# A change to a kernel

A Trainium2 kernel in Tile for eight cores. Each change is traced through the code before it is run; then its result is given, and at the end why.

## The inputs

The reference program's inputs, by name, type and shape, before any split over the cores:

~~~text
x: bfloat16 [2, 128, 64, 64]
L0_conv_gn_w: bfloat16 [128]
L0_conv_gn_b: bfloat16 [128]
L0_conv_w_qkv: bfloat16 [384, 128]
L0_conv_b_qkv: bfloat16 [384]
L0_conv_w_proj: bfloat16 [128, 128]
L0_conv_b_proj: bfloat16 [128]
L1_ffn_sigma: bfloat16 [16]
L1_ffn_phi: bfloat16 [4096, 16]
L1_ffn_M_u: bfloat16 [4, 3, 128, 128]
L1_ffn_M_phi_plus: bfloat16 [4, 16, 128, 128]
L1_ffn_M_phi_minus: bfloat16 [4, 16, 128, 128]
L1_ffn_log_weights: bfloat16 [4]
L1_ffn_gumbel: bfloat16 [4]
~~~

## The kernel

This version passes the check below.

~~~python
import numpy as np
import ml_dtypes
import concourse.bass as bass
from concourse import mybir
BF = mybir.dt.bfloat16
F32 = mybir.dt.float32
U32 = mybir.dt.uint32
AF = mybir.ActivationFunctionType
OP = mybir.AluOpType
GROUP = [list(range(8))]
def input_shard_spec():
    return {}
def _tables():
    bf = ml_dtypes.bfloat16
    tb = {}
    dh, h, w = 64, 64, 64
    inv = 1.0 / 10000.0 ** (np.arange(0, dh, 2, dtype=np.float32) / dh)
    fh = np.arange(h, dtype=np.float32)[:, None] * inv[None, :]
    fh_ = np.broadcast_to(fh[:, None, :], (h, w, 32))
    fw_ = np.broadcast_to(fh[None, :, :], (h, w, 32))
    fr = np.concatenate([fh_, fw_], axis=-1).reshape(h * w, dh)
    tb["cos"] = np.repeat(np.cos(fr), 2, axis=1).T.astype(bf)
    tb["sin"] = np.repeat(np.sin(fr), 2, axis=1).T.astype(bf)
    ident = np.eye(128)
    R = np.zeros((128, 128))
    for j in range(64):
        R[2 * j, 2 * j + 1] = -1
        R[2 * j + 1, 2 * j] = 1
    J = np.zeros((128, 128))
    for p in range(64):
        J[p, 64 + p] = -1
        J[64 + p, p] = 1
    E32 = np.zeros((128, 32))
    I64 = np.zeros((128, 64))
    for q in range(128):
        x = q % 32
        E32[q, 15 - x // 2 + 16 * (x % 2)] = 1
        I64[q, q % 64] = 1
    tb["mats"] = np.concatenate([ident, R.T, J.T, E32, I64], axis=1).astype(bf)
    g = np.zeros((128, 128), np.float32)
    for c in range(128):
        g[c, (c // 4) * 4:(c // 4) * 4 + 4] = 0.25
    tb["gmat"] = g
    f = np.arange(32)
    th = 2 * np.pi * (f[:, None] + 0.5) * np.arange(33)[None, :] / 64
    dft = np.stack([np.cos(th), -np.sin(th)], -1)
    tb["dft"] = np.stack([dft[4 * r:4 * r + 4, :32].transpose(1, 0, 2).reshape(256) for r in range(8)]).astype(bf)
    idf = []
    for r in range(8):
        a = np.stack([np.cos(th), -np.sin(th)], 0)[:, :, 4 * r:4 * r + 4] / 32
        idf.append(np.repeat(a.reshape(2, 1, 128), 64, axis=1).reshape(128, 128))
    tb["idft"] = np.stack(idf).astype(np.float32).astype(bf)
    cm = np.zeros((8, 32, 2, 4, 2))
    for r in range(8):
        for half in range(2):
            t = th[4 * r:4 * r + 4, 1:33] if half == 0 else th[4 * r:4 * r + 4, 0:32]
            cm[r, :, half, :, 0] = np.cos(t).T
            cm[r, :, half, :, 1] = -np.sin(t).T
        cm[r, 31, 0] = 0
    tb["cm"] = cm.reshape(8, 32, 16).astype(bf)
    sel = np.zeros((8, 32, 32, 2))
    for r in range(1, 8):
        sel[r, 30, 4 * r - 1, 0] = 1
        sel[r, 31, 4 * r - 1, 1] = 1
    tb["sel"] = sel.reshape(8, 32, 64).astype(bf)
    m = np.zeros((4, 4096))
    for i, fr_ in enumerate((1, 2, 4, 8)):
        m[i, :4096 // fr_] = 1
    tb["mask"] = m.astype(bf)
    return tb
def kernel(tc, ins, outs):
    nc = tc.nc
    out = outs[0]
    tb = {k: nc.inline_tensor(v, name="tb_" + k) for k, v in _tables().items()}
    xin = ins["x"]
    V, S, G, T_, Y = nc.vector, nc.scalar, nc.gpsimd, nc.tensor, nc.sync
    SC = float(1.0 / np.sqrt(32.0))
    pid = nc.sync.partition_id()
    PADF = 128
    DEN_LO, DEN_HI, VAR_LO = 2.0 ** -40, 2.0 ** 60, 1e-3
    dsk = nc.dram_tensor("dsk", [2, PADF + 128 * 128], BF)
    with tc.sbuf_pool(name="cst", bufs=1) as cst, \
         tc.sbuf_pool(name="big", bufs=4) as big, \
         tc.sbuf_pool(name="kvp", bufs=1) as kvp, \
         tc.sbuf_pool(name="wk", bufs=1) as wk, \
         tc.sbuf_pool(name="rot", bufs=2) as rot, \
         tc.sbuf_pool(name="pp", bufs=4) as pp, \
         tc.psum_pool(name="ps", bufs=2) as psS, \
         tc.psum_pool(name="pm", bufs=2) as psM, \
         tc.psum_pool(name="pa", bufs=1) as psA:
        def stile():
            return psS.tile([128, 1024], F32, name="S")
        def pm(shape=None, dt=F32):
            return psM.tile(shape or [128, 512], dt, name="pm")
        pcv = pm
        x_sb, xo_raw = [], []
        mats = cst.tile([128, 480], BF, name="mats")
        gmat = cst.tile([128, 128], F32, name="gmat")
        wq = cst.tile([128, 3, 128], BF, name="wq")
        wp = cst.tile([128, 128], BF, name="wp")
        vecs = cst.tile([128, 6], BF, name="vecs")
        xf = [xin[b].rearrange("c h w -> c (h w)") for b in range(2)]
        x0 = big.tile([128, 4096], BF, name="b8")
        for c in range(8):
            (Y if c % 2 == 0 else S).dma_start(out=x0[:, c * 512:(c + 1) * 512], in_=xf[0][:, c * 512:(c + 1) * 512])
        S.dma_start(out=mats[:], in_=tb["mats"][:, :])
        S.dma_start(out=wq[:], in_=ins["L0_conv_w_qkv"].rearrange("(t o) c -> o t c", o=128))
        S.dma_start(out=gmat[:], in_=tb["gmat"][:, :])
        S.dma_start(out=vecs[:, 0:1], in_=ins["L0_conv_gn_w"].rearrange("(c o) -> c o", o=1))
        S.dma_start(out=vecs[:, 1:2], in_=ins["L0_conv_gn_b"].rearrange("(c o) -> c o", o=1))
        S.dma_start(out=vecs[:, 2:5], in_=ins["L0_conv_b_qkv"].rearrange("(t c) -> c t", c=128))
        S.dma_start(out=wp[:], in_=ins["L0_conv_w_proj"][:, :])
        bp = cst.tile([1, 128], BF, name="bp")
        S.dma_start(out=bp[:], in_=ins["L0_conv_b_proj"].rearrange("(o c) -> o c", o=1))
        rt = [big.tile([128, 4096], BF, name="b8") for _ in range(2)]
        cs_o = cst.tile([128, 2, 512], BF, name="cs_o")
        xo = [cst.tile([128, 512], BF, name=f"xo{b}") for b in range(2)]
        Y.dma_start(out=xo[0][:], in_=xf[0][:, bass.ds(pid * 512, 512)])
        Y.dma_start(out=cs_o[:, 0, :], in_=tb["cos"][:, bass.ds(pid * 512, 512)])
        Y.dma_start(out=cs_o[:, 1, :], in_=tb["sin"][:, bass.ds(pid * 512, 512)])
        for c in range(4):
            sl = slice(c * 1024, (c + 1) * 1024)
            Y.dma_start(out=rt[0][:, sl], in_=tb["cos"][:, sl])
            Y.dma_start(out=rt[1][:, sl], in_=tb["sin"][:, sl])
        Y.dma_start(out=xo[1][:], in_=xf[1][:, bass.ds(pid * 512, 512)])
        x1 = big.tile([128, 4096], BF, name="b8")
        Y.dma_start(out=x1[:], in_=xf[1])
        x_sb = [x0, x1]
        ident = mats[:, 0:128]
        rT = mats[:, 128:256]
        jT = mats[:, 256:384]
        e32 = mats[:, 384:416]
        i64 = mats[:, 416:480]
        ones = cst.tile([128, 128], BF, name="ones")
        V.memset(ones[:], 1.0)
        zer = cst.tile([128, 128], BF, name="zer")
        V.memset(zer[:], 0.0)
        cb = cst.tile([128, 4], F32, name="cb")
        V.memset(cb[:, 0:1], 1e-6)
        V.memset(cb[:, 1:2], 1e-5)
        V.memset(cb[:, 2:3], -128.0)
        S.preload_act_table_set("natural_log_exp_and_others")
        wT = cst.tile([128, 6, 128], BF, name="wT")
        bias = cst.tile([128, 4], F32, name="bias")
        p = pm()
        T_.matmul(p[:, 0:256], lhsT=wq[:, 0, :], rhs=mats[:, 0:256], start=True, stop=True)
        T_.matmul(p[:, 256:512], lhsT=wq[:, 1, :], rhs=mats[:, 0:256], start=True, stop=True)
        V.tensor_copy(wT[:, 0:4, :], p[:].rearrange("p (a b) -> p a b", a=4))
        p = pcv()
        T_.matmul(p[:, 0:128], lhsT=wq[:, 2, :], rhs=ident, start=True, stop=True)
        T_.matmul(p[:, 128:256], lhsT=wp[:], rhs=ident, start=True, stop=True)
        T_.matmul(p[:, 256:258], lhsT=rT, rhs=vecs[:, 2:4], start=True, stop=True)
        V.tensor_copy(wT[:, 4:6, :], p[:, 0:256].rearrange("p (a b) -> p a b", a=2))
        V.tensor_copy(bias[:, 0:4:2], vecs[:, 2:4])
        V.tensor_copy(bias[:, 1:4:2], p[:, 256:258])
        be = cst.tile([1, 128], BF, name="be")
        p = pm()
        T_.matmul(p[0:1, 0:128], lhsT=vecs[:, 4:5], rhs=wT[:, 5, :], start=True, stop=True)
        V.tensor_tensor(be[:], p[0:1, 0:128], bp[:], op=OP.add)
        def rsqrt_ln(dst, var, bias_ap, scale=1.0):
            S.activation(out=dst, in_=var, func=AF.Ln, bias=bias_ap, scale=scale)
            S.activation(out=dst, in_=dst, func=AF.Exp, scale=-0.5)
        def prep_stats(b):
            st = wk.tile([128, 8, 6], F32, name=f"st{b}")
            for c in range(8):
                V.bn_stats(st[:, c, :], x_sb[b][:, c * 512:(c + 1) * 512])
            mv = wk.tile([128, 8], F32, name=f"mv{b}")
            V.bn_aggr(mv[:, 0:2], st[:].rearrange("p a b -> p (a b)"))
            V.scalar_tensor_tensor(mv[:, 1:2], mv[:, 0:1], mv[:, 0:1], mv[:, 1:2], op0=OP.mult, op1=OP.add)
            yield
            p = pm()
            T_.matmul(p[:, 0:2], lhsT=gmat[:], rhs=mv[:, 0:2], start=True, stop=True)
            V.tensor_copy(mv[:, 2:4], p[:, 0:2])
            V.scalar_tensor_tensor(mv[:, 4:5], mv[:, 2:3], mv[:, 2:3], mv[:, 3:4], op0=OP.mult, op1=OP.subtract)
            yield
            yield
            yield
            n = 4.0 * 4096.0
            rsqrt_ln(mv[:, 5:6], mv[:, 4:5], cb[:, 0:1], scale=-n / (n - 1.0))
            V.tensor_tensor(mv[:, 6:7], mv[:, 5:6], vecs[:, 0:1], op=OP.mult)
            V.scalar_tensor_tensor(mv[:, 7:8], mv[:, 2:3], mv[:, 6:7], vecs[:, 1:2], op0=OP.mult, op1=OP.subtract)
            V.tensor_scalar(xo[b][:], xo[b][:], mv[:, 6:7], mv[:, 7:8], op0=OP.mult, op1=OP.subtract)
            stat[b] = (mv[:, 6:7], mv[:, 7:8])
        stat, kvs, qs = {}, {}, {}
        def rope(dst, xsl, wi, bi, cs, sn):
            pk, pr = pm(), pm()
            T_.matmul(pk[:], lhsT=wT[:, wi, :], rhs=xsl, start=True, stop=True)
            T_.matmul(pr[:], lhsT=wT[:, wi + 1, :], rhs=xsl, start=True, stop=True)
            t1 = rot.tile([128, 512], BF, name="t1")
            t2 = rot.tile([128, 512], BF, name="t2")
            V.scalar_tensor_tensor(t1[:], pk[:], bias[:, bi:bi + 1], cs, op0=OP.add, op1=OP.mult)
            V.scalar_tensor_tensor(t2[:], pr[:], bias[:, bi + 1:bi + 2], sn, op0=OP.add, op1=OP.mult)
            V.tensor_tensor(dst, t1[:], t2[:], op=OP.add)
        def prep_q(b):
            q = wk.tile([128, 512], BF, name=f"q{b}")
            rope(q[:], xo[b][:], 0, 0, cs_o[:, 0, :], cs_o[:, 1, :])
            qs[b] = q
            kvs[b] = kvp.tile([128, 2, 4096], BF, name=f"kv{b}")
        def prep_k(b, c):
            A, nB = stat[b]
            sl = slice(c * 512, (c + 1) * 512)
            xs = x_sb[b][:, sl]
            V.tensor_scalar(xs, xs, A, nB, op0=OP.mult, op1=OP.subtract)
            rope(kvs[b][:, 0, sl], xs, 2, 2, rt[0][:, sl], rt[1][:, sl])
        def prep_v(b, c):
            sl = slice(c * 512, (c + 1) * 512)
            pv = pm()
            for i in range(4):
                T_.matmul(pv[:, i * 128:(i + 1) * 128], lhsT=x_sb[b][:, c * 512 + i * 128:c * 512 + (i + 1) * 128], rhs=wT[:, 4, :], start=True, stop=True)
            V.tensor_copy(kvs[b][:, 1, sl], pv[:])
        def ln_stats(src, mv, rs, i0, i1, tag):
            st = wk.tile([128, 4, 6], F32, name=f"ls{tag}")
            for i in range(i0, i1):
                V.bn_stats(st[:, i, :], src[:, i, :])
            for i in range(i0, i1):
                V.bn_aggr(mv[:, i, :], st[:, i, :])
        def ln_apply(src, dst, mv, rs, i0, i1):
            for i in range(i0, i1):
                V.tensor_scalar(dst[:, i, 0:128], src[:, i, :], mv[:, i, 0:1], rs[:, i:i + 1], op0=OP.subtract, op1=OP.mult)
        def transpose_to(dst, src, i0, i1):
            n = (i1 - i0) * 128
            pt = pm([128, n], BF)
            for i in range(i0, i1):
                T_.transpose(pt[:, (i - i0) * 128:(i - i0 + 1) * 128], src[:, i, 0:128], ident)
            V.tensor_copy(dst, pt[:])
        def gather(dst, src):
            with tc.collective(replica_groups=GROUP, shared_outs=[dst], sems=1) as cc:
                (recv,) = cc.sems
                cc.remote_dma_broadcast_einops(dst, src, remote_sem=recv, repeat="R p f -> S p R f")
                cc.wait_inc(recv, 16, acquire=[dst])
        def warm(acc, n=1):
            for _ in range(n):
                for h in range(4):
                    T_.matmul(acc[32 * h:32 * h + 32, 0:256], lhsT=zer[:, 0:32], rhs=mats[:, 0:256], start=False, stop=False, skip_group_check=True, tile_position=(0, 32 * h))
        def job0(b, half, u, box, mrow=None):
            hp, s0 = u % 2, (u // 2) * 2
            def qk():
                sp = stile()
                for j in range(2):
                    for h2 in range(2):
                        h = 2 * hp + h2
                        T_.matmul(sp[:, h2 * 512 + j * 256:h2 * 512 + j * 256 + 256], lhsT=kvs[b][32 * h:32 * h + 32, 0, (s0 + j) * 128:(s0 + j + 1) * 128], rhs=qs[b][32 * h:32 * h + 32, half * 256:half * 256 + 256], start=True, stop=mrow is None)
                        if mrow is not None:
                            T_.matmul(sp[:, h2 * 512 + j * 256:h2 * 512 + j * 256 + 256], lhsT=ones[32 * h:32 * h + 1, :], rhs=mrow[32 * h:32 * h + 1, 0:256], start=False, stop=True, tile_position=(32 * h, 0))
                box[u] = sp
            def ex():
                P = pp.tile([128, 1024], BF, name="P")
                S.activation(out=P[:], in_=box[u][:], func=AF.Exp, scale=SC)
                box[u] = P
            def av():
                if u == 1:
                    box["acc"] = psA.tile([128, 512], F32, name="acc")
                    T_.matmul(box["acc"][:], lhsT=zer[:, 0:128], rhs=wT[:, 0:4, :].rearrange("p a b -> p (a b)"), start=True, stop=False, skip_group_check=True)
                if hp == 0:
                    return
                acc = box["acc"]
                warm(acc)
                for j in range(2):
                    s = s0 + j
                    for dn in range(2):
                        for h in range(4):
                            P = box[u - 1 + h // 2]
                            lh = ones[:, 0:32] if dn else kvs[b][:, 1, s * 128 + 32 * h:s * 128 + 32 * h + 32]
                            T_.matmul(acc[32 * h:32 * h + 32, dn * 256:dn * 256 + 256], lhsT=lh, rhs=P[:, (h % 2) * 512 + j * 256:(h % 2) * 512 + j * 256 + 256], start=False, stop=(s == 31 and dn == 1), skip_group_check=True, tile_position=(0, 32 * h))
                if u == 31:
                    box["o"] = wk.tile([128, 512], F32, name="o0")
                    V.tensor_copy(box["o"][:], acc[:])
            return qk, ex, av
        def post0(b, half, box, res):
            o = box["o"]
            if half == 0:
                res["ok"] = wk.tile([128, 4], F32, name=f"ok{b}")
            ok = res["ok"]
            ck = rot.tile([128, 256], F32, name="t1")
            V.tensor_scalar(ck[:], o[:, 256:512], DEN_LO, DEN_HI, op0=OP.max, op1=OP.min)
            V.tensor_tensor(ck[:], ck[:], o[:, 256:512], op=OP.is_equal)
            V.tensor_reduce(ok[:, half:half + 1], ck[:], axis=mybir.AxisListType.X, op=OP.min)
            yield
            yield
            S.activation(out=o[:, 256:512], in_=o[:, 256:512], func=AF.Ln)
            S.activation(out=o[:, 256:512], in_=o[:, 256:512], func=AF.Exp, scale=-1.0)
            yield
            a = wk.tile([128, 256], BF, name="a0")
            V.tensor_tensor(a[:], o[:, 0:256], o[:, 256:512], op=OP.mult)
            yield
            yield
            if half == 0:
                res["t"] = wk.tile([128, 4, 128], F32, name="t")
                res["n1"] = wk.tile([128, 2, 516], BF, name="n1")
                res["mv"] = wk.tile([128, 4, 2], F32, name=f"lma{b}")
                res["rs"] = wk.tile([128, 4], F32, name=f"lra{b}")
                res["n1T"] = wk.tile([128, 512], BF, name="n1T")
                V.memset(res["n1"][:, :, 256:516], 1.0)
            t, mv, rs = res["t"], res["mv"], res["rs"]
            i0, i1 = 2 * half, 2 * half + 2
            pt = pm([128, 2, 128])
            for i in range(2):
                sl = slice(i * 128, (i + 1) * 128)
                xl = slice(half * 256 + i * 128, half * 256 + (i + 1) * 128)
                T_.matmul(pt[:, i, :], lhsT=a[:, sl], rhs=wT[:, 5, :], start=True, stop=False)
                T_.matmul(pt[:, i, :], lhsT=xo[b][:, xl], rhs=ident, start=False, stop=False)
                T_.matmul(pt[:, i, :], lhsT=ones[0:1, :], rhs=be[:], start=False, stop=True)
            V.tensor_copy(t[:, i0:i1, :], pt[:])
            ln_stats(t, mv, rs, i0, i1, f"a{b}")
            yield
            yield
            yield
            rsqrt_ln(rs[:, i0:i1], mv[:, i0:i1, 1], cb[:, 1:2])
            nn = res["n1"][:, half, 256:516].rearrange("p (a b) -> p a b", a=2)
            V.tensor_scalar(nn[:, :, 129], mv[:, i0:i1, 1], VAR_LO, ok[:, half:half + 1], op0=OP.is_ge, op1=OP.mult)
            for i in range(2):
                V.tensor_scalar(nn[:, i, 0:128], t[:, i0 + i, :], mv[:, i0 + i, 0:1], rs[:, i0 + i:i0 + i + 1], op0=OP.subtract, op1=OP.mult)
            yield
            yield
            transpose_to(res["n1"][:, half, 0:256], nn, 0, 2)
            G.tensor_copy(res["n1T"][:, half * 256:half * 256 + 256], res["n1"][:, half, 0:256])
            res[f"a{half}"] = wk.tile([128, 8, 516], BF, name=f"n1all{half}")
            gather(res[f"a{half}"][:], res["n1"][:, half, :])
        def job1(b, u, box, res, mrow=None):
            half, r = u // 8, u % 8
            def qk():
                ps = stile()
                al = res[f"a{half}"]
                for j in range(2):
                    T_.matmul(ps[:, j * 512:(j + 1) * 512], lhsT=al[:, r, j * 128:(j + 1) * 128], rhs=res["n1T"][:], start=True, stop=mrow is None)
                    if mrow is not None:
                        T_.matmul(ps[:, j * 512:(j + 1) * 512], lhsT=ones[0:1, :], rhs=mrow[0:1, :], start=False, stop=True)
                box[u] = ps
            def ex():
                P = pp.tile([128, 1024], BF, name="P")
                S.activation(out=P[:], in_=box[u][:], func=AF.Exp, bias=-128.0 if mrow is None else 0.0)
                box[u] = P
            def av():
                if u == 0:
                    box["acc"] = [psA.tile([128, 3, 129], F32, name="acc" if b else "cv"), pm([128, 129])]
                    T_.matmul(box["acc"][0][:].rearrange("p a b -> p (a b)"), lhsT=zer[:, 0:128], rhs=wT[:, 0:4, :].rearrange("p a b -> p (a b)")[:, 0:387], start=True, stop=False, skip_group_check=True)
                a3, a1 = box["acc"]
                al, P = res[f"a{half}"], box[u]
                for j in range(2):
                    for i in range(4):
                        last = u == 15 and j == 1
                        T_.matmul(a3[:, i, :] if i < 3 else a1[:], lhsT=P[:, j * 512 + i * 128:j * 512 + (i + 1) * 128], rhs=al[:, r, 256 + j * 130:256 + j * 130 + 129], start=(i == 3 and u == 0 and j == 0), stop=(last and i >= 2), skip_group_check=True)
                if u == 15:
                    t1 = wk.tile([128, 4, 128], F32, name="t1f")
                    rr = wk.tile([128, 4], F32, name="r1")
                    V.reciprocal(rr[:, 0:3], a3[:, :, 128])
                    V.reciprocal(rr[:, 3:4], a1[:, 128:129])
                    for i in range(4):
                        src = a3[:, i, 0:128] if i < 3 else a1[:, 0:128]
                        V.scalar_tensor_tensor(t1[:, i, :], src, rr[:, i:i + 1], res["t"][:, i, :], op0=OP.mult, op1=OP.add)
                    box["t1"] = t1
            return qk, ex, av
        okp = cst.tile([128, 4], F32, name="okp")
        okf = cst.tile([1, 1], U32, name="okf")
        def agree():
            okb = rot.tile([128, 1], BF, name="okb")
            V.tensor_reduce(okb[:], okp[:], axis=mybir.AxisListType.X, op=OP.min)
            p = pm()
            T_.matmul(p[0:1, 0:1], lhsT=okb[:], rhs=ones[:, 0:1], start=True, stop=True)
            V.tensor_scalar(okf[:], p[0:1, 0:1], 127.5, None, op0=OP.is_lt)
        def max0(b, half):
            mc = wk.tile([128, 2, 4, 8], F32, name="mO")
            mb = wk.tile([128, 2, 4], BF, name="U")
            for i in range(2):
                for h in range(4):
                    for c in range(8):
                        p = pm()
                        T_.matmul(p[:], lhsT=qs[b][32 * h:32 * h + 32, half * 256 + i * 128:half * 256 + i * 128 + 128], rhs=kvs[b][32 * h:32 * h + 32, 0, c * 512:(c + 1) * 512], start=True, stop=True)
                        V.tensor_reduce(mc[:, i, h, c:c + 1], p[:], axis=mybir.AxisListType.X, op=OP.max)
            V.tensor_reduce(mb[:], mc[:], axis=mybir.AxisListType.X, op=OP.max)
            row = wk.tile([128, 512], BF, name="oT")
            V.memset(row[:], 0.0)
            for h in range(4):
                p = pm()
                for i in range(2):
                    T_.matmul(p[32 * h:32 * h + 1, i * 128:(i + 1) * 128], lhsT=mb[:, i, h:h + 1], rhs=ident, start=True, stop=True, tile_position=(0, 32 * h))
                V.tensor_scalar(row[32 * h:32 * h + 1, 0:256], p[32 * h:32 * h + 1, 0:256], -1.0, None, op0=OP.mult)
            return row
        def max1(res):
            mc = wk.tile([128, 4, 8], F32, name="mO")
            mb = wk.tile([128, 4], BF, name="U")
            for i in range(4):
                for c in range(8):
                    p = pm()
                    for half in range(2):
                        T_.matmul(p[:, half * 256:half * 256 + 256], lhsT=res["n1T"][:, i * 128:(i + 1) * 128], rhs=res[f"a{half}"][:, c, 0:256], start=True, stop=True)
                    V.tensor_reduce(mc[:, i, c:c + 1], p[:], axis=mybir.AxisListType.X, op=OP.max)
            V.tensor_reduce(mb[:], mc[:], axis=mybir.AxisListType.X, op=OP.max)
            row = wk.tile([128, 512], BF, name="oT")
            p = pm()
            for i in range(4):
                T_.matmul(p[0:1, i * 128:(i + 1) * 128], lhsT=mb[:, i:i + 1], rhs=ident, start=True, stop=True)
            V.tensor_scalar(row[0:1, :], p[0:1, :], -1.0, None, op0=OP.mult)
            return row
        def guarded():
            def run(js):
                for j in js:
                    for part in j:
                        part()
            Y.dma_start(out=xo[0][:], in_=xf[0][:, bass.ds(pid * 512, 512)])
            Y.dma_start(out=xo[1][:], in_=xf[1][:, bass.ds(pid * 512, 512)])
            for b in range(2):
                x_sb[b] = big.tile([128, 4096], BF, name="b8")
                Y.dma_start(out=x_sb[b][:], in_=xf[b])
                for i, n in enumerate(("cos", "sin")):
                    rt[i] = big.tile([128, 4096], BF, name="b8")
                    Y.dma_start(out=rt[i][:], in_=tb[n][:, :])
                drain(prep_stats(b))
                prep_q(b)
                for c in range(8):
                    prep_k(b, c)
                    prep_v(b, c)
                res = {}
                for half in range(2):
                    row, box = max0(b, half), {}
                    run([job0(b, half, s, box, row) for s in range(32)])
                    drain(post0(b, half, box, res))
                row, box = max1(res), {}
                run([job1(b, u, box, res, row) for u in range(16)])
                drain(post1(b, box, res))
                drain(stu(b, res, True))
        def post1(b, box, res):
            t1 = box["t1"]
            mv = wk.tile([128, 4, 2], F32, name="lmb")
            rs = wk.tile([128, 4], F32, name="lrb")
            ln_stats(t1, mv, rs, 0, 4, "b")
            yield
            yield
            yield
            rsqrt_ln(rs[:], mv[:, :, 1], cb[:, 1:2])
            n2 = wk.tile([128, 4, 128], BF, name="n2")
            ln_apply(t1, n2, mv, rs, 0, 4)
            res["aN2"] = wk.tile([128, 8, 512], BF, name="aN2")
            gather(res["aN2"][:], n2[:].rearrange("p a b -> p (a b)"))
            for half in range(2):
                al = res[f"a{half}"][:, :, 256:516].rearrange("p r (a c) -> p r a c", a=2)[:, :, :, 129]
                V.tensor_reduce(okp[:, 2 * b + half:2 * b + half + 1], al, axis=mybir.AxisListType.XY, op=OP.min)
            t1b = wk.tile([128, 4, 128], BF, name="t1b")
            G.tensor_copy(t1b[:], t1[:])
            yield
            yield
            res["t1T"] = wk.tile([128, 512], BF, name="t1T")
            transpose_to(res["t1T"][:], t1b, 0, 4)
            res["n2T"] = wk.tile([128, 514], BF, name="n2T")
            transpose_to(res["n2T"][:, 2:514], n2, 0, 4)
        spc, tmat = [], []
        def stu_prep():
            lg = cst.tile([1, 8], F32, name="lg")
            lb = cst.tile([1, 8], BF, name="lb")
            mx = cst.tile([1, 8], F32, name="mx")
            mi = cst.tile([1, 8], U32, name="mi")
            S.dma_start(out=lb[:, 0:4], in_=ins["L1_ffn_log_weights"].rearrange("(o c) -> o c", o=1))
            S.dma_start(out=lb[:, 4:8], in_=ins["L1_ffn_gumbel"].rearrange("(o c) -> o c", o=1))
            V.memset(lg[:], -3.0e38)
            V.tensor_tensor(lg[:, 0:4], lb[:, 0:4], lb[:, 4:8], op=OP.add)
            V.max_with_indices(mx[:], mi[:], lg[:])
            idx = nc.sync.value_load(mi[0:1, 0:1], min_val=0, max_val=3)
            mp = big.tile([128, 16, 128], BF, name="b8")
            mm = big.tile([128, 16, 128], BF, name="b8")
            Y.dma_start(out=mp[:], in_=ins["L1_ffn_M_phi_plus"][bass.ds(idx, 1)].rearrange("a k d e -> d (a k) e"))
            Y.dma_start(out=mm[:], in_=ins["L1_ffn_M_phi_minus"][bass.ds(idx, 1)].rearrange("a k d e -> d (a k) e"))
            mu = cst.tile([128, 3, 128], BF, name="mu")
            Y.dma_start(out=mu[:], in_=ins["L1_ffn_M_u"][bass.ds(idx, 1)].rearrange("a k d e -> d (a k) e"))
            mk = cst.tile([128, 512], BF, name="mk")
            msrc = tb["mask"][bass.ds(idx, 1), bass.ds(pid * 512, 512)]
            Y.dma_start(out=mk[:], in_=msrc.to_broadcast([128, 512]))
            W = cst.tile([128, 16, 2, 128], BF, name="W")
            spc.extend([W, mu, mk])
            G.tensor_tensor(W[:, :, 0, :], mp[:], mm[:], op=OP.add)
            G.tensor_tensor(W[:, :, 1, :], mp[:], mm[:], op=OP.subtract)
            ph = big.tile([32, 128, 16], BF, name="b8")
            S.dma_start(out=ph[:], in_=ins["L1_ffn_phi"].rearrange("(m r) k -> m r k", m=32))
            sg = cst.tile([32, 16], BF, name="sg")
            sgf = cst.tile([32, 16], F32, name="sgf")
            S.dma_start(out=sg[:], in_=ins["L1_ffn_sigma"].rearrange("(o k) -> o k", o=1).to_broadcast([32, 16]))
            for _ in range(6):
                yield
            S.activation(out=sgf[:], in_=sg[:], func=AF.Ln)
            S.activation(out=sgf[:], in_=sgf[:], func=AF.Exp, scale=0.25)
            V.tensor_tensor(ph[:], ph[:], sgf[:].unsqueeze(1).to_broadcast([32, 128, 16]), op=OP.mult)
            cm = cst.tile([32, 16], BF, name="cm")
            Y.dma_start(out=cm[:], in_=tb["cm"][bass.ds(pid, 1)].rearrange("a m n -> (a m) n"))
            ext = big.tile([16, 2, 16, 64], BF, name="b8")
            for _ in range(10):
                yield
            for ch in range(4):
                yield
                p = pm()
                T_.matmul(p[0:16, :], lhsT=cm[:], rhs=ph[:, ch * 32:(ch + 1) * 32, :].rearrange("m r k -> m (r k)"), start=True, stop=True)
                for eo in range(2):
                    V.tensor_copy(ext[:, eo, :, ch * 16:(ch + 1) * 16], p[0:16, :].rearrange("p (i two k) -> p two k i", two=2, k=16)[:, eo])
            for eo in range(2):
                for half in range(2):
                    dst = bass.AP(dsk, eo * (PADF + 16384) + PADF + half * 64, [[2048, 8], [128, 16], [1, 64]])
                    Y.dma_start(out=dst, in_=ext[8 * half:8 * half + 8, eo, :, :])
            zpad = bass.AP(dsk, 0, [[PADF + 16384, 2], [1, PADF]])
            Y.dma_start(out=zpad, in_=zer[0:2, 0:PADF])
            Tt = cst.tile([128, 2, 4, 16, 2, 64], BF, name="Tt")
            for f in range(4):
                for slot in range(2):
                    tmp = big.tile([128, 2, 16, 128], BF, name="b8")
                    for par in range(2):
                        eo = slot if par == 0 else 1 - slot
                        sh = 1 if (par == 1 and slot == 0) else 0
                        src = bass.AP(dsk, eo * (PADF + 16384) + PADF + f * 4096 - sh - 63, [[1, 64], [1, 4096]])
                        Y.dma_start(out=tmp[64 * par:64 * par + 64].rearrange("p a b c -> p (a b c)"), in_=src)
                    V.tensor_copy(Tt[:, slot, f].rearrange("p k c x -> p c k x"), tmp[:, :, :, 64:128])
            spc.append(Tt)
        def tr_prep():
            dc = cst.tile([128, 256], BF, name="dc")
            Y.dma_start(out=dc[:], in_=tb["dft"][bass.ds(pid, 1), :].to_broadcast([128, 256]))
            D = cst.tile([128, 32, 258], BF, name="D")
            for j in range(32):
                G.tensor_tensor(D[:, j, 0:256].rearrange("p (f x) -> p f x", x=32), e32.unsqueeze(1).to_broadcast([128, 8, 32]), dc[:, 8 * j:8 * j + 8].unsqueeze(2).to_broadcast([128, 8, 32]), op=OP.mult)
            Y.dma_start(out=D[96:128, :, 256:258], in_=tb["sel"][bass.ds(pid, 1)].rearrange("a q (j x) -> (a q) j x", x=2))
            ic = cst.tile([128, 128], BF, name="ic")
            Y.dma_start(out=ic[:], in_=tb["idft"][bass.ds(pid, 1)].rearrange("a c n -> (a c) n"))
            I = cst.tile([128, 128, 64], BF, name="I")
            for j in range(8):
                G.tensor_tensor(I[:, 16 * j:16 * j + 16, :], i64.unsqueeze(1).to_broadcast([128, 16, 64]), ic[:, 16 * j:16 * j + 16].unsqueeze(2).to_broadcast([128, 16, 64]), op=OP.mult)
            tmat.extend([D, I])
        def stu(b, res, tail):
            (W, mu, mk, Tt), (D, I) = spc, tmat
            t1T, n2T, aN2 = res["t1T"], res["n2T"], res["aN2"]
            ev = [0]
            def evac(dst, src):
                ev[0] += 1
                if tail and ev[0] % 2 == 0:
                    S.activation(out=dst, in_=src, func=AF.Copy)
                else:
                    V.tensor_copy(dst, src)
            U = wk.tile([128, 8, 2, 4, 16], BF, name="U")
            def dft(groups, tiles):
                for j in range(32):
                    for g, pt in zip(groups, tiles):
                        n = 258 if g == 3 else 256
                        T_.matmul(pt[:, 0:n], lhsT=aN2[32 * g:32 * g + 32, j // 4, (j % 4) * 128:(j % 4 + 1) * 128], rhs=D[32 * g:32 * g + 32, j, 0:n], start=(j == 0), stop=(j == 31), tile_position=(32 * g, 0))
                    if j % 4 == 3 and j < 31:
                        yield "hold"
                for g, pt in zip(groups, tiles):
                    evac(U[:, :, :, 3 - g, :], pt[:, 0:256].rearrange("p (f e x) -> p f e x", f=8, e=2))
                    if g == 3:
                        V.tensor_copy(n2T[:, 0:2], pt[:, 256:258])
                yield
            if tail:
                sa, sb = stile(), stile()
                yield from dft((0, 1, 2, 3), (sa[:, 0:512], sa[:, 512:1024], sb[:, 0:512], sb[:, 512:1024]))
            else:
                yield from dft((0, 1), (pm(), pm()))
                yield from dft((2, 3), (pm(), pm()))
            mO = wk.tile([128, 4, 2, 128], BF, name="mO")
            aO = kvp.tile([128, 4, 8, 256], BF, name=f"kv{b}")
            zt = {}
            def proj2(f, st):
                c, kk = st // 4, (st % 4) * 2
                kh, k0 = kk // 4, (kk % 4) * 2
                if c == 0 and kk % 4 == 0:
                    zt[f, kh] = big.tile([128, 8, 2, 2, 128], BF, name="b8")
                z = zt[f, kh]
                if tail:
                    sp = stile()
                    ps = [sp[:, 0:512], sp[:, 512:1024]]
                else:
                    ps = [pm()[:], pm()[:]]
                for u in range(2):
                    k = 2 * (kk + u)
                    T_.matmul(ps[u][0:64, :], lhsT=U[:, 2 * f + c, 0, :, :].rearrange("p a b -> p (a b)"), rhs=W[:, k:k + 2, 0:2, :], start=True, stop=True, tile_position=(0, 0))
                    T_.matmul(ps[u][64:128, :], lhsT=U[:, 2 * f + c, 1, :, :].rearrange("p a b -> p (a b)"), rhs=W[:, k:k + 2, ::-1, :], start=True, stop=True, tile_position=(0, 64))
                if tail:
                    evac(z[:, k0:k0 + 4, :, c, :], sp[:].rearrange("p (k s e) -> p k s e", k=4, s=2))
                else:
                    for u in range(2):
                        evac(z[:, k0 + 2 * u:k0 + 2 * u + 2, :, c, :], ps[u].rearrange("p (k s e) -> p k s e", k=2, s=2))
            accs = {}
            def conv4(f, st):
                slot, k4 = st // 4, (st % 4) * 4
                if st == 0:
                    accs[f] = psA.tile([128, 2, 2, 128], F32, name="cv")
                for k in range(k4, k4 + 4):
                    for c in range(2):
                        T_.matmul(accs[f][64 * c:64 * c + 64, slot, :, :], lhsT=Tt[:, slot, f, k, c, :], rhs=zt[f, k // 8][:, k % 8, slot, :, :], start=(k == 0), stop=(k == 15), tile_position=(0, 64 * c))
                if st == 7:
                    ab = rot.tile([128, 2, 2, 128], BF, name="ab")
                    evac(ab[:], accs[f][:])
                    accs[f] = ab
            def comb(f):
                po = pm([128, 2, 128])
                T_.matmul(po[:], lhsT=ident, rhs=accs[f][:, :, 0, :], start=True, stop=False)
                T_.matmul(po[:], lhsT=jT, rhs=accs[f][:, :, 1, :], start=False, stop=True)
                V.tensor_copy(mO[:, f, :, :], po[:])
                gather(aO[:, f], mO[:, f].rearrange("p b c -> p (b c)"))
            for f in range(5):
                for st in range(8):
                    if f < 4:
                        proj2(f, st)
                    if f > 0:
                        conv4(f - 1, st)
                    if st == 1 and f > 1:
                        comb(f - 2)
                    yield
            comb(3)
            yield
            acc = psA.tile([128, 4, 64, 2], F32, name="cv")
            for i in range(3):
                T_.matmul(acc[:].rearrange("p a b c -> p (a b c)"), lhsT=mu[:, i, :], rhs=n2T[:, 2 - i:514 - i], start=(i == 0), stop=False, skip_group_check=True)
            for f in range(4):
                for r in range(8):
                    fg = 4 * r + f
                    for slot in range(2):
                        T_.matmul(acc[:, :, :, slot], lhsT=aO[:, f, r, slot * 128:slot * 128 + 128], rhs=I[:, 4 * fg:4 * fg + 4, :], start=False, stop=(f == 3 and r == 7 and slot == 1), skip_group_check=True)
                    if r % 2 == 1:
                        yield
            o = wk.tile([128, 512], BF, name="oT")
            V.tensor_tensor(o[:], acc[:].rearrange("p a b c -> p (a b c)"), mk[:], op=OP.mult)
            V.tensor_tensor(o[:], o[:], t1T[:], op=OP.add)
            ao = wk.tile([128, 8, 512], BF, name="aN2")
            gather(ao[:], o[:])
            Y.dma_start(out=out[b].rearrange("c h w -> c (h w)"), in_=ao[:].rearrange("p a b -> p (a b)"))
        def drain(g):
            for _ in g:
                pass
        drain(prep_stats(0))
        prep_q(0)
        prep_k(0, 0)
        prep_v(0, 0)
        tr_prep()
        res = [{}, {}]
        box0 = {(b, h): {} for b in range(2) for h in range(2)}
        box1 = [{}, {}]
        jobs, at = [], {}
        def add(js):
            i = len(jobs)
            jobs.extend(js)
            return i
        def when(i, g):
            at.setdefault(i, []).append(g)
        def units(*fs):
            for f in fs:
                f()
                yield
        add([job0(0, 0, s, box0[0, 0]) for s in range(32)])
        for c in range(1, 8):
            when(4 * (c - 1), units(lambda c=c: prep_k(0, c), lambda c=c: prep_v(0, c)))
        i = add([job0(0, 1, s, box0[0, 1]) for s in range(32)])
        when(i, lambda: post0(0, 0, box0[0, 0], res[0]))
        when(i, prep_stats(1))
        when(i + 7, units(lambda: prep_q(1)))
        when(i + 25, stu_prep)
        for c in range(8):
            when(i + 8 + 2 * c, units(lambda c=c: prep_k(1, c), lambda c=c: prep_v(1, c)))
        i = add([job0(1, 0, s, box0[1, 0]) for s in range(16)])
        when(i, lambda: post0(0, 1, box0[0, 1], res[0]))
        add([job1(0, u, box1[0], res[0]) for u in range(16)])
        i = add([job0(1, 0, s, box0[1, 0]) for s in range(16, 32)])
        when(i, lambda: post1(0, box1[0], res[0]))
        FILL = i + 10
        i = add([job0(1, 1, s, box0[1, 1]) for s in range(32)])
        when(i, lambda: post0(1, 0, box0[1, 0], res[1]))
        n0 = len(jobs)
        jobs1 = [job1(1, u, box1[1], res[1]) for u in range(16)]
        fill, act, hold = None, [], False
        with tc.manual_schedule(engines={mybir.EngineType.PE, mybir.EngineType.Activation}):
            def step(i):
                nonlocal fill, act, hold
                for g in at.get(i, []):
                    act.append(g() if callable(g) else g)
                if not hold:
                    for g in list(act):
                        try:
                            next(g)
                        except StopIteration:
                            act.remove(g)
                if fill is not None:
                    try:
                        hold = next(fill) == "hold"
                    except StopIteration:
                        fill, hold = None, False
            jobs[0][0]()
            jobs[1][0]()
            for i in range(n0):
                if i == FILL:
                    fill = stu(0, res[0], False)
                jobs[i][1]()
                if i + 2 < n0:
                    jobs[i + 2][0]()
                jobs[i][2]()
                step(i)
            def filler(n):
                nonlocal fill, hold
                while fill is not None and (n > 0 or hold):
                    n -= 1
                    try:
                        hold = next(fill) == "hold"
                    except StopIteration:
                        fill, hold = None, False
            filler(0)
            while act:
                step(-1)
            for _ in post0(1, 1, box0[1, 1], res[1]):
                filler(1)
            jobs1[0][0]()
            jobs1[1][0]()
            for i in range(16):
                jobs1[i][1]()
                if i + 2 < 16:
                    jobs1[i + 2][0]()
                jobs1[i][2]()
                filler(1)
            for _ in post1(1, box1[1], res[1]):
                filler(2)
            agree()
            filler(1000)
            drain(stu(1, res[1], True))
        flag = nc.values_load(okf[0:1, 0:1], min_val=0, max_val=1)
        with tc.If(flag > 0):
            guarded()
~~~

## The check

Each version is built for the chip and then run in the instruction-level simulator with its race detector on. The run must end, and the outputs must be finite and agree with the reference within bounds. A version can fail by a data race, a semaphore race, a deadlock, NaN or inf, wrong values, a read of memory that it has not written, or a refusal by the build. The simulator fills memory that was never written with NaN and refuses most reads of bytes that still belong to an earlier tile. Tile gives a tile its slot at its first write; tiles of one tag take their slots in the order in which the code first writes them, while other ready work may be reordered; a deadlock over slots is found when the kernel is built.

## Change 1, to the kernel above

~~~diff
--- before.py
+++ after.py
@@ -19,8 +19,7 @@
     fh_ = np.broadcast_to(fh[:, None, :], (h, w, 32))
     fw_ = np.broadcast_to(fh[None, :, :], (h, w, 32))
     fr = np.concatenate([fh_, fw_], axis=-1).reshape(h * w, dh)
-    tb["cos"] = np.repeat(np.cos(fr), 2, axis=1).T.astype(bf)
-    tb["sin"] = np.repeat(np.sin(fr), 2, axis=1).T.astype(bf)
+    tb["cs"] = np.stack([np.repeat(t, 2, axis=1).T for t in (np.cos(fr), np.sin(fr))]).astype(bf)
     ident = np.eye(128)
     R = np.zeros((128, 128))
     for j in range(64):
@@ -39,7 +38,7 @@
     tb["mats"] = np.concatenate([ident, R.T, J.T, E32, I64], axis=1).astype(bf)
     g = np.zeros((128, 128), np.float32)
     for c in range(128):
-        g[c, (c // 4) * 4:(c // 4) * 4 + 4] = 0.25
+        g[c, (c // 4) * 4:(c // 4) * 4 + 4] = 0.25 / 8
     tb["gmat"] = g
     f = np.arange(32)
     th = 2 * np.pi * (f[:, None] + 0.5) * np.arange(33)[None, :] / 64
@@ -100,29 +99,27 @@
         wp = cst.tile([128, 128], BF, name="wp")
         vecs = cst.tile([128, 6], BF, name="vecs")
         xf = [xin[b].rearrange("c h w -> c (h w)") for b in range(2)]
-        x0 = big.tile([128, 4096], BF, name="b8")
-        for c in range(8):
-            (Y if c % 2 == 0 else S).dma_start(out=x0[:, c * 512:(c + 1) * 512], in_=xf[0][:, c * 512:(c + 1) * 512])
+        xo = [cst.tile([128, 512], BF, name=f"xo{b}") for b in range(2)]
+        for b in range(2):
+            Y.dma_start(out=xo[b][:], in_=xf[b][:, bass.ds(pid * 512, 512)])
         S.dma_start(out=mats[:], in_=tb["mats"][:, :])
         S.dma_start(out=wq[:], in_=ins["L0_conv_w_qkv"].rearrange("(t o) c -> o t c", o=128))
         S.dma_start(out=gmat[:], in_=tb["gmat"][:, :])
         S.dma_start(out=vecs[:, 0:1], in_=ins["L0_conv_gn_w"].rearrange("(c o) -> c o", o=1))
         S.dma_start(out=vecs[:, 1:2], in_=ins["L0_conv_gn_b"].rearrange("(c o) -> c o", o=1))
         S.dma_start(out=vecs[:, 2:5], in_=ins["L0_conv_b_qkv"].rearrange("(t c) -> c t", c=128))
-        S.dma_start(out=wp[:], in_=ins["L0_conv_w_proj"][:, :])
-        bp = cst.tile([1, 128], BF, name="bp")
-        S.dma_start(out=bp[:], in_=ins["L0_conv_b_proj"].rearrange("(o c) -> o c", o=1))
+        x0 = big.tile([128, 4096], BF, name="b8")
         rt = [big.tile([128, 4096], BF, name="b8") for _ in range(2)]
         cs_o = cst.tile([128, 2, 512], BF, name="cs_o")
-        xo = [cst.tile([128, 512], BF, name=f"xo{b}") for b in range(2)]
-        Y.dma_start(out=xo[0][:], in_=xf[0][:, bass.ds(pid * 512, 512)])
-        Y.dma_start(out=cs_o[:, 0, :], in_=tb["cos"][:, bass.ds(pid * 512, 512)])
-        Y.dma_start(out=cs_o[:, 1, :], in_=tb["sin"][:, bass.ds(pid * 512, 512)])
-        for c in range(4):
-            sl = slice(c * 1024, (c + 1) * 1024)
-            Y.dma_start(out=rt[0][:, sl], in_=tb["cos"][:, sl])
-            Y.dma_start(out=rt[1][:, sl], in_=tb["sin"][:, sl])
-        Y.dma_start(out=xo[1][:], in_=xf[1][:, bass.ds(pid * 512, 512)])
+        Y.dma_start(out=cs_o[:], in_=tb["cs"][:, :, bass.ds(pid * 512, 512)].rearrange("t c n -> c t n"))
+        bp = cst.tile([1, 128], BF, name="bp")
+        for lo, hi in ((0, 512), (512, 1536), (1536, 2560), (2560, 4096)):
+            Y.dma_start(out=x0[:, lo:hi], in_=xf[0][:, lo:hi])
+            for i in range(2):
+                Y.dma_start(out=rt[i][:, lo:hi], in_=tb["cs"][i, :, lo:hi])
+            if lo == 512:
+                Y.dma_start(out=wp[:], in_=ins["L0_conv_w_proj"][:, :])
+                Y.dma_start(out=bp[:], in_=ins["L0_conv_b_proj"].rearrange("(o c) -> o c", o=1))
         x1 = big.tile([128, 4096], BF, name="b8")
         Y.dma_start(out=x1[:], in_=xf[1])
         x_sb = [x0, x1]
@@ -160,27 +157,37 @@
         def rsqrt_ln(dst, var, bias_ap, scale=1.0):
             S.activation(out=dst, in_=var, func=AF.Ln, bias=bias_ap, scale=scale)
             S.activation(out=dst, in_=dst, func=AF.Exp, scale=-0.5)
-        def prep_stats(b):
-            st = wk.tile([128, 8, 6], F32, name=f"st{b}")
-            for c in range(8):
-                V.bn_stats(st[:, c, :], x_sb[b][:, c * 512:(c + 1) * 512])
-            mv = wk.tile([128, 8], F32, name=f"mv{b}")
-            V.bn_aggr(mv[:, 0:2], st[:].rearrange("p a b -> p (a b)"))
-            V.scalar_tensor_tensor(mv[:, 1:2], mv[:, 0:1], mv[:, 0:1], mv[:, 1:2], op0=OP.mult, op1=OP.add)
-            yield
+        def gather(dst, src):
+            with tc.collective(replica_groups=GROUP, shared_outs=[dst], sems=1) as cc:
+                (recv,) = cc.sems
+                cc.remote_dma_broadcast_einops(dst, src, remote_sem=recv, repeat="R p f -> S p R f")
+                cc.wait_inc(recv, 16, acquire=[dst])
+        def gn_stats():
+            bs = wk.tile([128, 2, 6], F32, name="bs")
+            own = cst.tile([128, 2, 2], F32, name="own")
+            every = cst.tile([128, 8, 4], F32, name="every")
+            mv = cst.tile([128, 6, 2], F32, name="mv")
+            for b in range(2):
+                V.bn_stats(bs[:, b, :], xo[b][:])
+                V.bn_aggr(own[:, b, :], bs[:, b, :])
+                V.scalar_tensor_tensor(own[:, b, 1:2], own[:, b, 0:1], own[:, b, 0:1], own[:, b, 1:2], op0=OP.mult, op1=OP.add)
+            gather(every[:], own[:].rearrange("p a b -> p (a b)"))
+            V.tensor_reduce(mv[:, 0:2, :].rearrange("p k b -> p b k"), every[:].rearrange("p r (b k) -> p b k r", b=2), axis=mybir.AxisListType.X, op=OP.add)
             p = pm()
-            T_.matmul(p[:, 0:2], lhsT=gmat[:], rhs=mv[:, 0:2], start=True, stop=True)
-            V.tensor_copy(mv[:, 2:4], p[:, 0:2])
-            V.scalar_tensor_tensor(mv[:, 4:5], mv[:, 2:3], mv[:, 2:3], mv[:, 3:4], op0=OP.mult, op1=OP.subtract)
-            yield
-            yield
-            yield
+            T_.matmul(p[:, 0:4], lhsT=gmat[:], rhs=mv[:, 0:2, :].rearrange("p a b -> p (a b)"), start=True, stop=True)
+            V.tensor_copy(mv[:, 0:2, :].rearrange("p a b -> p (a b)"), p[:, 0:4])
+            mean, ex2 = mv[:, 0, :], mv[:, 1, :]
+            V.tensor_tensor(mv[:, 2, :], mean, mean, op=OP.mult)
+            V.tensor_tensor(mv[:, 2, :], mv[:, 2, :], ex2, op=OP.subtract)
             n = 4.0 * 4096.0
-            rsqrt_ln(mv[:, 5:6], mv[:, 4:5], cb[:, 0:1], scale=-n / (n - 1.0))
-            V.tensor_tensor(mv[:, 6:7], mv[:, 5:6], vecs[:, 0:1], op=OP.mult)
-            V.scalar_tensor_tensor(mv[:, 7:8], mv[:, 2:3], mv[:, 6:7], vecs[:, 1:2], op0=OP.mult, op1=OP.subtract)
-            V.tensor_scalar(xo[b][:], xo[b][:], mv[:, 6:7], mv[:, 7:8], op0=OP.mult, op1=OP.subtract)
-            stat[b] = (mv[:, 6:7], mv[:, 7:8])
+            rsqrt_ln(mv[:, 3, :], mv[:, 2, :], cb[:, 0:1], scale=-n / (n - 1.0))
+            V.tensor_tensor(mv[:, 4, :], mv[:, 3, :], vecs[:, 0:1].to_broadcast([128, 2]), op=OP.mult)
+            V.tensor_tensor(mv[:, 5, :], mean, mv[:, 4, :], op=OP.mult)
+            V.tensor_tensor(mv[:, 5, :], mv[:, 5, :], vecs[:, 1:2].to_broadcast([128, 2]), op=OP.subtract)
+            for b in range(2):
+                stat[b] = (mv[:, 4, b:b + 1], mv[:, 5, b:b + 1])
+        def norm_own(b):
+            V.tensor_scalar(xo[b][:], xo[b][:], stat[b][0], stat[b][1], op0=OP.mult, op1=OP.subtract)
         stat, kvs, qs = {}, {}, {}
         def rope(dst, xsl, wi, bi, cs, sn):
             pk, pr = pm(), pm()
@@ -223,11 +230,6 @@
             for i in range(i0, i1):
                 T_.transpose(pt[:, (i - i0) * 128:(i - i0 + 1) * 128], src[:, i, 0:128], ident)
             V.tensor_copy(dst, pt[:])
-        def gather(dst, src):
-            with tc.collective(replica_groups=GROUP, shared_outs=[dst], sems=1) as cc:
-                (recv,) = cc.sems
-                cc.remote_dma_broadcast_einops(dst, src, remote_sem=recv, repeat="R p f -> S p R f")
-                cc.wait_inc(recv, 16, acquire=[dst])
         def warm(acc, n=1):
             for _ in range(n):
                 for h in range(4):
@@ -402,10 +404,10 @@
             for b in range(2):
                 x_sb[b] = big.tile([128, 4096], BF, name="b8")
                 Y.dma_start(out=x_sb[b][:], in_=xf[b])
-                for i, n in enumerate(("cos", "sin")):
+                for i in range(2):
                     rt[i] = big.tile([128, 4096], BF, name="b8")
-                    Y.dma_start(out=rt[i][:], in_=tb[n][:, :])
-                drain(prep_stats(b))
+                    Y.dma_start(out=rt[i][:], in_=tb["cs"][i])
+                norm_own(b)
                 prep_q(b)
                 for c in range(8):
                     prep_k(b, c)
@@ -525,7 +527,7 @@
             ev = [0]
             def evac(dst, src):
                 ev[0] += 1
-                if tail and ev[0] % 2 == 0:
+                if ev[0] % (2 if tail or mode[0] else 4) == 0:
                     S.activation(out=dst, in_=src, func=AF.Copy)
                 else:
                     V.tensor_copy(dst, src)
@@ -619,11 +621,13 @@
         def drain(g):
             for _ in g:
                 pass
-        drain(prep_stats(0))
+        gn_stats()
+        norm_own(0)
         prep_q(0)
         prep_k(0, 0)
         prep_v(0, 0)
         tr_prep()
+        mode = [0]
         res = [{}, {}]
         box0 = {(b, h): {} for b in range(2) for h in range(2)}
         box1 = [{}, {}]
@@ -643,19 +647,18 @@
             when(4 * (c - 1), units(lambda c=c: prep_k(0, c), lambda c=c: prep_v(0, c)))
         i = add([job0(0, 1, s, box0[0, 1]) for s in range(32)])
         when(i, lambda: post0(0, 0, box0[0, 0], res[0]))
-        when(i, prep_stats(1))
-        when(i + 7, units(lambda: prep_q(1)))
-        when(i + 25, stu_prep)
+        when(i + 24, stu_prep)
+        when(i - 2, units(lambda: norm_own(1), lambda: prep_q(1)))
         for c in range(8):
-            when(i + 8 + 2 * c, units(lambda c=c: prep_k(1, c), lambda c=c: prep_v(1, c)))
+            when(i + 4 * c - (c == 0), units(lambda c=c: prep_k(1, c), lambda c=c: prep_v(1, c)))
         i = add([job0(1, 0, s, box0[1, 0]) for s in range(16)])
         when(i, lambda: post0(0, 1, box0[0, 1], res[0]))
         add([job1(0, u, box1[0], res[0]) for u in range(16)])
         i = add([job0(1, 0, s, box0[1, 0]) for s in range(16, 32)])
         when(i, lambda: post1(0, box1[0], res[0]))
-        FILL = i + 10
         i = add([job0(1, 1, s, box0[1, 1]) for s in range(32)])
         when(i, lambda: post0(1, 0, box0[1, 0], res[1]))
+        FILL = i
         n0 = len(jobs)
         jobs1 = [job1(1, u, box1[1], res[1]) for u in range(16)]
         fill, act, hold = None, [], False
@@ -693,11 +696,14 @@
                         hold = next(fill) == "hold"
                     except StopIteration:
                         fill, hold = None, False
+            mode[0] = 1
             filler(0)
             while act:
                 step(-1)
             for _ in post0(1, 1, box0[1, 1], res[1]):
                 filler(1)
+            filler(2)
+            mode[0] = 0
             jobs1[0][0]()
             jobs1[1][0]()
             for i in range(16):
@@ -705,11 +711,17 @@
                 if i + 2 < 16:
                     jobs1[i + 2][0]()
                 jobs1[i][2]()
+                if i % 4 == 1:
+                    filler(1)
+            mode[0] = 1
+            for _ in post1(1, box1[1], res[1]):
                 filler(1)
-            for _ in post1(1, box1[1], res[1]):
-                filler(2)
+            n = [0]
+            while fill is not None:
+                n[0] += 1
+                filler(1)
+            print("left", n[0])
             agree()
-            filler(1000)
             drain(stu(1, res[1], True))
         flag = nc.values_load(okf[0:1, 0:1], min_val=0, max_val=1)
         with tc.If(flag > 0):
~~~

### Trace

1. The hunks, in the diff's order.
 - `tb["cs"]` stacks cos and sin as [2, 128?, 4096]; `gmat` becomes 0.25/8.
 - Loads: `xo` first; `x0`, `rt[0]`, `rt[1]` (tag "b8") are filled in four column ranges; `cs_o` by one DMA; `wp` and `bp` move to Y.
 - `prep_stats` gives way to `gn_stats` (tiles `bs`, `own`, `every`, `mv`, one `gather`, one "pm" bank) and `norm_own`; `gather` moves up.
 - `guarded` reads `tb["cs"][i]` and calls `norm_own(b)`.
 - `evac` chooses Activation by `mode[0]`.
 - Schedule: `stu_prep` from i+25 to i+24; `norm_own(1)`/`prep_q(1)` at i-2; `prep_k(1,c)`/`prep_v(1,c)` from i+8+2c to i+4c (c=0 at i-1); `FILL = i`; the filler counts change; a host `print`.

2. Shapes of the tables. `fr` is [4096, 64]; the repeat gives [4096, 128], transposed to [128, 4096]. The stack is [2, 128, 4096]. `tb["cs"][:, :, ds(pid*512, 512)].rearrange("t c n -> c t n")` is [128, 2, 512], equal to `cs_o`. `tb["cs"][i, :, lo:hi]` is [128, hi-lo]. The ranges 0-512, 512-1536, 1536-2560, 2560-4096 cover all 4096 columns. The guarded reload also takes [128, 4096]. Every renamed read has its bytes.

3. Weights on Y. `wp` is written when `lo == 512` and is read by the later `T_.matmul(p[:, 128:256], lhsT=wp[:]...)`; `bp` is read by `be`. Both are written earlier in the code, so Tile's dependency tracking puts the waits in.

4. Does the new statistic equal the old one? Each core holds 512 of 4096 pixels. `own[:, b, :]` is (mean, var), then slot 1 becomes mean² + var. `gather` sends 4 floats per partition; `every` is [128, 8, 4], flat index 2b+k. The reduce reads "p r (b k) -> p b k r" and writes `mv[:, 0:2, :]` viewed as p b k, so row k column b holds the sum over 8 cores. `gmat` with 0.25/8 averages cores and the four channels. `mv[:, 2]` = mean² - E[x²] = -var, with scale -n/(n-1) and bias 1e-6. Row 4 is rstd·w, row 5 is mean·A - b, and `norm_own` computes x·A - nB. The values agree.

5. Is `xo[b]` intact when `bn_stats` reads it? `norm_own(0)` follows `gn_stats`, and `norm_own(1)` runs much later. The gather has its own semaphore and `wait_inc(recv, 16, acquire=[dst])`, in the form of the other gathers. `mv` is a `cst` tile with bufs=1 and a single writer set, so `stat` survives to `guarded`. This closes.

6. `mode` is bound before any `stu` generator body runs; `evac` reads it at call time. Activation may read PSUM and write SBUF bf16. Legal.

7. Now the moved jobs. In the main loop, each trip i issues `ex` of job i, `qk` of job i+2, `av` of job i, then `step(i)`. The second group starts at i = 32. `norm_own(1)` falls at step 30 and `prep_q(1)` at 31. At step 31 `prep_k(1,0)` is appended behind that generator, so `qs[1]` and `kvs[1]` exist first. c=3 runs at 44/45; c=6 at 56/57; c=7 gives `prep_k(1,7)` at 60 and `prep_v(1,7)` at 61. The first `qk` of `job0(1,0,...)` is job 64, issued at trip 62, after all of them.

8. Tag "b8" has four slots: `x0`, `rt[0]`, `rt[1]`, `x1`, in order of first write. `stu_prep` starts at 32+24 = 56. Before its first yield it writes `mp`, `mm` (DMAs on Y) and `ph` by `S.dma_start(out=ph[:], ...)`. These are the fifth, sixth and seventh tiles of the tag. Which slots are free then? `x0` was last read by `prep_v(0,7)` at step 25, so `mp` has its slot. `rt[0]` and `rt[1]` are still read by `prep_k(1,6)` at 56 and by `prep_k(1,7)` at 60, and `x1` by `prep_v(1,7)` at 61. A tile is released only after all of its accessors, later ones included.

9. In the earlier version c=7 came at 32+8+14 = 54 and 55, and `stu_prep` at 57. All readers of `rt` and `x1` were then ahead of `mm` and `ph` in the code. The change puts them four trips behind.

10. Does waiting merely delay the DMAs? `mm` sits on Y, and no part of `prep_k(1,7)` needs Y. `ph` is on S, and the loop runs under `tc.manual_schedule(engines={PE, Activation})`. The S stream in code order is: exp of job 56, `lb` DMAs, `ph` DMA, `sg` DMA, exp of job 57, 58, 59, 60. The `ph` DMA comes behind `mm` in the tag's order of first writes, and `mm` needs one of `rt[0]`, `rt[1]`, `x1`. Those come free only after `prep_k(1,7)`.

11. What does `prep_k(1,7)` need? Its `rope` multiplies `pk` and `pr` by `rt` on Vector, and these come from matmuls on PE at step 60. PE order before them: `av` of job 57 (u = 25, odd, so it reads `P` of u 24 and 25), then `av` of 59. `av` of 57 waits for the exp of job 57 on S. That exp is behind the `ph` DMA in the fixed S order. The circle is: `ph` waits for the release of `rt`, which waits for Vector at step 60, which waits for PE at step 60, which waits for exp 57, which waits for `ph`.

12. Can a reorder open it? Vector and Y may be reordered, but every edge of the circle runs through PE order, S order, data, or the slots of the tag. Only if DMAs issued from S were exempt from the manual order would it open; the line naming `Activation` as an engine gives no such exemption. A different slot does not exist: the tag has four, one goes to `mp`, and tiles of the tag are first written in code order, so `ph` cannot pass `mm`.

13. Remaining places. `FILL = i` (job 96) starts `stu` when `spc` must hold four entries. `stu_prep` takes 6 + 10 + 4 yields from step 56 and ends near 76, before 96. `tmat` is filled before the loop. `post1(0)` starts at step 80 and needs few yields, so `n2T` exists by 96. `print` only runs on the host. The final loop drains `fill` before `stu(1)`.

14. Weighing: the arithmetic, shapes and gather close. The slot circle of steps 8 to 12 depends on no timing, and it is met while slots are assigned at build. The forecast is a deadlock over "b8" slots.

Verdict before the run: it deadlocks (chance of passing: 10 in 100).

### Result

The version deadlocked.

~~~text
concourse.bass_interp.DeadlockException: Deadlock detected!
Tile n1_3149 (needed by I-3153, InstMemset from kernel.py::295) is waiting for a slot of tag 'n1' (without tag= or offset=, a tile's tag is its name) of pool 'wk' (bufs=1); all of that tag's slots are held by n1_1113.
Tile S_1576 (needed by I-1577, InstMatmult from kernel.py::244) is waiting for a slot of tag 'S' (without tag= or offset=, a tile's tag is its name) of pool 'ps' (bufs=2); all of that tag's slots are held by S_1497, S_1524.
Tile b8_1549 (needed by I-1551, InstDMACopy from kernel.py::463) is waiting for a slot of tag 'b8' (without tag= or offset=, a tile's tag is its name) of pool 'big' (bufs=4); all of that tag's slots are held by b8_139, b8_140, b8_1548, b8_158.
If the tiles on a line above must be live at the same time, raise bufs= for their tag or give some of them another tag.
Core 0, ins I-1553, InstDMACopy from kernel.py::465 deadlocked waiting for instruction I-1551, InstDMACopy from kernel.py::463 to start in instruction I-1553
Core 0, ins I-1555, InstDMACopy from kernel.py::468 deadlocked waiting for instruction I-1553, InstDMACopy from kernel.py::465 to start in instruction I-1555
Core 0, ins I-1557, InstTensorTensor from kernel.py::471 deadlocked waiting for instruction I-1551, InstDMACopy from kernel.py::463 to complete in instruction I-1557
Core 0, ins I-1558, InstTensorTensor from kernel.py::472 deadlocked waiting for instruction I-1551, InstDMACopy from kernel.py::463 to complete in instruction I-1558
Core 0, ins I-1560, InstDMACopy from kernel.py::474 deadlocked waiting for instruction I-1551, InstDMACopy from kernel.py::463 to start in instruction I-1560
Core 0, ins I-1563, InstDMACopy from kernel.py::477 deadlocked waiting for instruction I-1560, InstDMACopy from kernel.py::474 to start in instruction I-1563
Core 0, ins I-1575, InstActivation from kernel.py::250 deadlocked waiting for instruction I-1563, InstDMACopy from kernel.py::477 to start in instruction I-1575
[cut]
~~~

## Trying a fix

Steps 8 to 11 found it: `b8_1549` is `mm`, behind it `ph`'s I-1560, then I-1563 and exp I-1575. `stu_prep` must follow step 61. Same slip: `post1(1)` writes `t1T` and `n2T` after 53 `stu(0)` advances; advances 58 and 74 read the old tiles.

~~~diff
--- before.py
+++ after.py
@@ -648,5 +648,5 @@
         i = add([job0(0, 1, s, box0[0, 1]) for s in range(32)])
         when(i, lambda: post0(0, 0, box0[0, 0], res[0]))
-        when(i + 24, stu_prep)
+        when(i + 30, stu_prep)
         when(i - 2, units(lambda: norm_own(1), lambda: prep_q(1)))
         for c in range(8):
@@ -716,5 +716,5 @@
             mode[0] = 1
             for _ in post1(1, box1[1], res[1]):
-                filler(1)
+                filler(6)
             n = [0]
             while fill is not None:
~~~

`stu_prep` now starts at step 62, behind the last reads of `rt` and `x1`, and ends at 82, before `FILL` at 112. Five `filler(6)` calls cover the 26 advances left of 74, so `stu(0)` ends before `post1`'s transposes; otherwise these would hold both `pm` banks that `comb(3)` needs. Remaining risk: `proj2` runs during `job1(1)` with one free `pm` bank, yet its first evacuation can free that bank. A pass is likely. Chance of passing: 77 in 100.

The patched version passed the check.

The run confirms that the two hunks together pass; the patched version was not run on a chip. `when(i + 30, stu_prep)` cures the reported circle, six steps later than the change had it. The try's "must follow step 61" is stricter than needed: with `i + 29` the list `act` would call `prep_v(1,7)` ahead of `stu_prep` within step 61, so that the last readers would still come first in the code. No run tested `when(i + 30, stu_prep)` alone, so the second circle is counted from the code, not proven. That hunk gives up the change's slow draining of `stu(0)` during `post1(1)`. By the same count, draining the fill just before `post1`'s last part should also do.

## Why change 1 failed

The deciding rule has three parts: by the check's text, tiles of one tag are first written in code order; as step 8 says, a slot comes free only after every reader of its tile; and, on an engine listed in `tc.manual_schedule`, an instruction that has to wait holds up everything written after it. The message shows the rule at work. PE already stalls at `qk` of job 59, which needs the `S` slot that the exp of job 57 would free. The waits on `S` and `n1` are consequences.

The kernel before the change was safe because its last readers of `rt` and `x1` came at 54 and 55, before `stu_prep` at 57.

The code holds a second circle, which the message does not show. A copy out of PSUM that waits for its SBUF slot keeps its `pm` bank. Both copies at the end of `post1(1)` would do so while `stu(0)` still has `comb(3)` to issue, and PE cannot reach the last reads of `n2T` and `t1T` without a bank for it. Before the change, two advances per yield brought `stu(0)` to its end first.

On a chip. The build stops while the instructions are being ordered, so no program exists and nothing reaches a chip.

The trace in hindsight. The forecast was right. Steps 8 to 11 decided it. The result settles step 12's doubt: the exp of job 57 waits for a DMA on S, so DMAs from S are not exempt from the fixed order.

Step 13 is false in three places. "`FILL = i` (job 96)" should be 112, as 32+32+16+16+16 jobs precede it, and "`post1(0)` starts at step 80" should be 96. So "`n2T` exists by 96" is false too; it is written at 101. Its conclusion for the main loop survives: `stu_prep` ends at 76 and `post1(0)`, with 5 yields, at 101, both before 112. Its last sentence, that the final loop drains `fill` before `stu(1)`, is true but looks at the wrong boundary: by the count in the try, the end of `post1(1)` comes before that loop.

Step 9's four trips hold for `prep_k(1,7)` at 60; `prep_v(1,7)`, the last reader of `x1`, is at 61, five behind. In the patched version `stu_prep` starts at 62, after both.

To carry over. When a change moves or slows a generator, list for each shared tag the step of the last reader of the tile that still holds the slot, and compare it with the next tile's first write. If a waiting write sits on a queue with a fixed order, or holds a PSUM bank, check whether those readers depend on later work of that queue or on that bank.
